# A change to a kernel

A Trainium2 kernel in Tile. Each change is traced through the code before it is run; then its result is given, and at the end why.

## The inputs

From the reference program:

~~~python
kernel_name = 'mk_decoder_preln_d1_seqx_r4_e13d2f'
~~~

The reference program's inputs, by name, type and shape:

~~~text
x: float32 [32, 256, 256]
ctx_1024: float32 [32, 77, 256]
mask_Bx1xSxS2_bk0: bool [32, 1, 256, 77]
L0_attn_Wq: float32 [256, 128]
L0_attn_Wk: float32 [256, 128]
L0_attn_Wv: float32 [256, 256]
L0_attn_Ws: float32 [256, 256]
L0_attn_Wg: float32 [256, 256]
L0_attn_Wo: float32 [256, 256]
L0_attn_qconv_w: float32 [128, 1, 4]
L0_attn_kconv_w: float32 [128, 1, 4]
L0_attn_vconv_w: float32 [256, 1, 4]
L0_attn_gnorm_w: float32 [64]
L0_xattn_W_q: float32 [256, 256]
L0_xattn_W_k: float32 [256, 256]
L0_xattn_W_v: float32 [256, 256]
L0_xattn_W_proj: float32 [256, 256]
L0_xattn_b_proj: float32 [256]
L0_ffn_gate_w: float32 [256, 8]
L0_ffn_Wu: float32 [8, 256, 64]
L0_ffn_Wv: float32 [8, 256, 64]
L0_ffn_Wo: float32 [8, 64, 256]
~~~

## The kernel

This version passes the check below. Parts that the changes do not touch are left out, as marked.

~~~python
import heapq
from collections import defaultdict
from contextlib import ExitStack
import concourse.bass as bass
import concourse.tile as tile
from concourse import mybir
from concourse.bass import ts
from concourse._compat import with_exitstack
F32 = mybir.dt.float32
U8 = mybir.dt.uint8
AF = mybir.ActivationFunctionType
ALU = mybir.AluOpType
AX = mybir.AxisListType
PSUM = bass.MemoryType.PSUM
P = 128
EPS = 1e-5
NEG = -1e10
H, HK, HV, M = 4, 32, 64, 64
ROPE_BASE = 10000.0
XH, XD = 16, 16
QH, NQ = 4, 4
NB, KB = 3, 103
KR = 112
NE, R = 8, 64
C_ID = 0
C_MASK = C_ID + P
C_COS = C_MASK + 3 * P
C_SIN = C_COS + 256
C_BLK = C_SIN + 256
C_REV = C_BLK + QH
C_END = C_REV + NE
PE, DVE, ACT, POOL, SP = "PE", "DVE", "ACT", "POOL", "SP"
RANK_SELF, RANK_CROSS, RANK_EXPERTS = 0.0, -1.0, 3.0
HOP = {PE: 150.0, DVE: 40.0, ACT: 40.0, POOL: 80.0, SP: 60.0}
TAIL = {PE: 170.0, DVE: 80.0, ACT: 105.0, POOL: 40.0}
ISSUE, LANDING = 500.0, 2500.0
def rows128(count, columns):
    return 10 + count * max(2 * columns, 260) / 2.4
def turns(count):
    return count * 109.0
def dve(columns, each=1.17):
    return each * columns
def act(columns, pointer=False):
    return 75 + 0.82 * columns + (80 if pointer else 0)
def pool(columns, each=1.78):
    return 80 + each * columns
CAUSAL, APPLY, AV = 850.0, 800.0, 1000.0
EACH = 190.0
class Event:
    time = None
class Buffer:
    def __init__(self, flow, tag, slot, uses):
        self.flow, self.tag, self.slot, self.uses, self.until = flow, tag, slot, uses, 0.0
        self.tile = None
    def drop(self, at=None):
        self.until = max(self.until, self.flow.finish if at is None else at)
        self.uses -= 1
        if not self.uses:
            self.flow.give(self)
class Take:
    def __init__(self, tag, uses=1):
        self.tag, self.uses = tag, uses
class Flow:
    def __init__(self, slots):
        self.slots = {tag: [(0.0, i) for i in range(n)] for tag, n in slots.items()}
        self.banks = [0.0] * slots["bank"]
        self.free = defaultdict(float)
        self.busy = defaultdict(float)
        self.threads = []
        self.finish = 0.0
        self.count = 0
    def start(self, rank, part):
        self.count += 1
        thread = [rank, self.count, self.finish, part, None, None]
        thread[4] = next(part)
        self.threads.append(thread)
        self.threads.sort(key=lambda t: t[:2])
    def event(self):
        return Event()
    def set(self, event, at=None):
        event.time = self.finish if at is None else at
    def resume(self, thread, value=None):
        self.finish = thread[2]
        try:
            thread[4] = thread[3].send(value)
        except StopIteration:
            self.threads.remove(thread)
    def give(self, buffer):
        if buffer.tag == "bank":
            self.banks[buffer.slot] = buffer.until
        elif buffer.tag == "bank2":
            self.banks[2 * buffer.slot] = self.banks[2 * buffer.slot + 1] = buffer.until
        else:
            heapq.heappush(self.slots[buffer.tag], (buffer.until, buffer.slot))
    def bank(self, tag, hold=False):
        banks = self.banks
        if tag == "bank":
# ... lines 98 to 114 left out
    def settle(self):
        moved = True
        while moved:
            moved = False
            for thread in list(self.threads):
# ... lines 120 to 124 left out
                elif isinstance(wish, Take) and self.slots[wish.tag]:
# ... lines 126 to 128 left out
                    moved = True
    def run(self):
        while True:
            self.settle()
            if not self.threads:
                return
            best = None
            for thread in self.threads:
                if isinstance(thread[4], tuple):
                    engine = thread[4][0]
                    hop = 0.0 if engine == thread[5] else HOP[engine]
                    begin = max(thread[2] + hop, self.free[engine])
                    if len(thread[4]) > 2:
                        got = self.bank(thread[4][2])
                        if not got:
                            continue
                        begin = max(begin, got[0] + HOP[engine])
                    if best is None or begin < best[0]:
                        best = begin, thread
            assert best, "every thread waits"
            begin, thread = best
            engine, ns = thread[4][:2]
            self.free[engine] = begin + ns
            self.busy[engine] += ns
            thread[2] = begin + ns + TAIL.get(engine, 0.0)
            thread[5] = engine
            if engine == SP:
                landing = Event()
                landing.time = begin + ns + LANDING
                self.resume(thread, landing)
            elif len(thread[4]) > 2:
                tag = thread[4][2]
                self.resume(thread, Buffer(self, tag, self.bank(tag, True)[1], 1))
            else:
                self.resume(thread)
@with_exitstack
def decoder_layer(
# ... lines 166 to 181 left out
    xwkT,
    xwvT,
    xwpT,
    bproj,
    gate_w,
    ewu,
    ewv,
    ewo,
    consts,
    out,
):
    nc = tc.nc
    B, T, D = x.shape
    S2 = ctxT.shape[2]
    ND = D // P
    NTT = T // P
    assert (T, D) == (256, 256) and B % 2 == 0
    const = ctx.enter_context(tc.tile_pool(name="const", bufs=1))
    work = ctx.enter_context(tc.tile_pool(name="work", bufs=1))
    small = ctx.enter_context(tc.tile_pool(name="small", bufs=6))
    dram = ctx.enter_context(
        tc.tile_pool(name="dram", bufs=2, space=bass.MemoryType.DRAM)
    )
    psum = ctx.enter_context(tc.tile_pool(name="psum", bufs=1, space=PSUM))
    TOK = [P, NTT, D]
    FEA = [P, ND, T]
    shapes = {
        "bank": (8, [P, 512]), "bank2": (0, [P, 2, 512]), "f": (35, TOK),
        "x": (8, TOK), "cx": (3, [P, ND, S2]), "mk": (3, [P, NTT, S2], U8),
        "h": TOK, "hT_a": FEA, "hT_x": FEA, "hT_e": (1, [P, ND, 2 * T]),
        "y": FEA, "th": FEA, "y2": FEA, "rp": FEA, "qk": FEA,
        "v": TOK, "E": TOK, "ET": FEA, "Rz": FEA, "cp": (4, [P, 2, 3 * P]),
        "okT": FEA, "ok": [P, NTT * H, M], "WT": FEA, "gate": [P, NTT * H, HV],
        "QT": FEA, "Kb": (2, [P, ND, QH, S2]), "V": (1, [S2, NQ, QH * XD]), "Vb": (2, [KR, NQ, NB, QH * XD]),
        "cap": (2, [P, NTT, S2]), "s": (3, [P, XH * S2 + 1]), "eT": (4, [KB, NB, NTT, P]),
        "ao": FEA,
        "esT": (1, [P, NE * R // P, 2 * T]), "wB": (1, [P, 2, 2 * T]), "e_th": [P, 2 * T],
    }
    flow = Flow({tag: s[0] for tag, s in shapes.items() if isinstance(s, tuple)})
    pairs = [psum.tile([P, 2, 512], F32, name=f"pair{i}", bufs=1) for i in range(4)]
    def take(tag, uses=1, name=None):
        shape = shapes[tag]
        kind = tag if isinstance(shape, tuple) else "f"
        buf = yield Take(kind, uses)
        dtype = F32
        if kind == tag:
            dtype = shape[2] if len(shape) > 2 else F32
            shape = shape[1]
        buf.tile = work.tile(
            shape, dtype, tag=f"{kind}{buf.slot}", name=name or tag, bufs=1
        )
        return buf
    def fill(tag, ns):
        buf = yield PE, ns, tag
        buf.tile = pairs[buf.slot] if tag == "bank2" else pairs[buf.slot // 2][:, buf.slot % 2, :]
        return buf
    def more(buf, ns):
        if buf is None:
            return (yield from fill("bank", ns))
        yield PE, ns
        return buf
    cst = const.tile([P, C_END], F32, name="cst")
    ident = cst[:, C_ID : C_ID + P]
    tri = cst[:, C_MASK : C_MASK + P]
    ones = cst[:, C_MASK + P : C_MASK + 2 * P]
    cos = cst[:, C_COS : C_COS + T]
    sin = cst[:, C_SIN : C_SIN + T]
    blk4 = cst[:, C_BLK : C_BLK + QH]
    rev = cst[:, C_REV : C_REV + NE]
    xs, kept = {}, {}
    loaded = [flow.event() for _ in range(B)]
    given = [flow.event() for _ in range(B)]
    attended = [flow.event() for _ in range(B)]
    crossed = [flow.event() for _ in range(B)]
    def fetch_x(n):
        buf = yield from take("x", name="xs")
        yield SP, ISSUE
        xs[n] = buf
        nc.sync.dma_start(out=buf.tile, in_=x[n].rearrange("(t p) d -> p t d", p=P))
        flow.set(loaded[n], flow.finish + 2 * LANDING)
    def fetch_all():
        for n in range(1, B):
            yield from fetch_x(n)
    def fetch_context(n):
        if n >= 3:
            yield attended[n - 3]
        cx = yield from take("cx", 2)
        mk = yield from take("mk")
        yield SP, 2 * ISSUE
        nc.sync.dma_start(out=cx.tile, in_=ctxT[n].rearrange("(c p) k -> p c k", p=P))
        nc.sync.dma_start(out=mk.tile, in_=mask[n, 0].rearrange("(t p) k -> p t k", p=P))
        kept[n] = cx, mk
        flow.set(given[n], flow.finish + LANDING)
    flow.start(0, fetch_x(0))
    flow.run()
    nc.sync.dma_start(out=cst, in_=consts)
    def weight(w, name):
        t = const.tile([P, w.shape[0] // P, w.shape[1]], F32, name=name)
        nc.sync.dma_start(out=t, in_=w.rearrange("(c p) n -> p c n", p=P))
        return t
    wq_s, wk_s = weight(wq, "wq_s"), weight(wk, "wk_s")
    conv = const.tile([P, 4, 4], F32, name="conv")
    nc.sync.dma_start(out=conv[:, 0, :], in_=qconv.rearrange("p o k -> p (o k)"))
    nc.sync.dma_start(out=conv[:, 1, :], in_=kconv.rearrange("p o k -> p (o k)"))
    nc.sync.dma_start(
        out=conv[:, 2:4, :], in_=vconv.rearrange("(c p) o k -> p c (o k)", p=P)
    )
    ws_s, wv_s = weight(ws, "ws_s"), weight(wv, "wv_s")
    wg_s, wo_s = weight(wg, "wg_s"), weight(wo, "wo_s")
    gn = const.tile([P, 1], F32, name="gn")
    for i in range(P // HV):
        nc.sync.dma_start(
            out=gn[i * HV : (i + 1) * HV, :], in_=gnorm.rearrange("(v o) -> v o", o=1)
        )
    xq_s, xk_s = weight(xwqT, "xq_s"), weight(xwkT, "xk_s")
    xv_s, xp_s = weight(xwvT, "xv_s"), weight(xwpT, "xp_s")
    bp = const.tile([P, D], F32, name="bp")
    nc.sync.dma_start(
        out=bp, in_=bproj.rearrange("(o d) -> o d", o=1).to_broadcast([P, D])
    )
    gate_s = weight(gate_w, "gate_s")
    eu_s = const.tile([P, ND, NE, R], F32, name="eu_s")
    ev_s = const.tile([P, ND, NE, R], F32, name="ev_s")
    for c in range(ND):
        nc.sync.dma_start(out=eu_s[:, c], in_=ewu[:, ts(c, P), :].rearrange("e p r -> p e r"))
        nc.sync.dma_start(out=ev_s[:, c], in_=ewv[:, ts(c, P), :].rearrange("e p r -> p e r"))
    NEC = NE * R // P
    eo_s = const.tile([P, NEC, D], F32, name="eo_s")
    nc.sync.dma_start(
        out=eo_s, in_=ewo.rearrange("e r d -> (e r) d").rearrange("(c p) d -> p c d", p=P)
    )
    mhalf = const.tile([P, NTT * H], F32, name="mhalf")
    nc.vector.memset(mhalf, -0.5)
    nc.vector.tensor_scalar(wo_s, wo_s, gn, 0.5, ALU.mult, ALU.mult)
    def halves(ps):
        return ps.rearrange("p (t n) -> p t n", t=2)
    def rsqrt(var, n, scale):
        t = small.tile([P, n], F32, tag=f"rs_t{n}", name="rs_t")
        r = small.tile([P, n], F32, tag=f"rs_r{n}", name="rs_r")
        yield DVE, 80
        nc.vector.tensor_scalar(t, var, scale, EPS, ALU.mult, ALU.add)
        yield POOL, 400 + 155 * n
        nc.gpsimd.tensor_tensor(r, t, mhalf[:, :n], ALU.pow)
        return r
    def turn_to(src, tag, done):
        ps = yield from fill("bank", turns(4))
        pv = halves(ps.tile)
        for c in range(ND):
            for t in range(2):
                nc.tensor.transpose(pv[:, c, ts(t, P)], src[:, t, ts(c, P)], ident)
        done.drop()
        return ps, pv
    def layernorm_T(xt, hT):
        st = small.tile([P, NTT, 6], F32, tag="ln_st", name="ln_st")
        mv = small.tile([P, NTT, 2], F32, tag="ln_mv", name="ln_mv")
        for t in range(NTT):
            yield DVE, 530
            nc.vector.bn_stats(st[:, t, :], xt[:, t, :])
            nc.vector.bn_aggr(mv[:, t, :], st[:, t, :])
        rstd = yield from rsqrt(mv[:, :, 1], NTT, 1.0)
        off = small.tile([P, NTT], F32, tag="ln_off", name="ln_off")
        yield DVE, 80
        nc.vector.scalar_tensor_tensor(off, mv[:, :, 0], -1.0, rstd, ALU.mult, ALU.mult)
        h = yield from take("h", name="ln_h")
        for t in range(NTT):
            yield ACT, act(D) + 160
            nc.scalar.activation(
                h.tile[:, t, :], xt[:, t, :], AF.Identity, bias=off[:, t : t + 1],
                scale=rstd[:, t : t + 1],
            )
        ps, pv = yield from turn_to(h.tile, "hT_ps", h)
        yield ACT, act(512)
        nc.scalar.copy(hT, pv)
        ps.drop()
    def project_T(hT, w, c, ps):
        for d in range(ND):
            nc.tensor.matmul(
                ps, lhsT=w[:, d, ts(c, P)], rhs=hT[:, d, :],
                start=(d == 0), stop=(d == ND - 1),
            )
    def project(hT, w, pv):
        n = w.shape[1]
        for t in range(NTT):
            for d in range(n):
                nc.tensor.matmul(
                    pv[:, t, :], lhsT=hT[:, d, ts(t, P)], rhs=w[:, d, :],
                    start=(d == 0), stop=(d == n - 1),
                )
    def causal_products(lhs, rhs, rows):
        ps = yield from fill("bank2", CAUSAL)
        for first, last, i0, t0 in ((0, 2 * P, 0, 0), (2 * P, 3 * P, P, P)):
# ... lines 373 to 379 left out
        nc.scalar.copy(a.tile[:, :, P : 2 * P], ps.tile[:, :, P : 2 * P])
        yield DVE, dve(4 * P)
        ends = [
            t[:, :, : 3 * P].rearrange("p u (a n) -> p u a n", n=P)[:, :, ::2]
            for t in (a.tile, ps.tile)
        ]
        nc.vector.tensor_tensor(
            ends[0], ends[1], tri.unsqueeze(1).unsqueeze(1).to_broadcast([P, 2, 2, P]), ALU.mult,
        )
        ps.drop()
        return a
    def causal_apply_T(a, v, c, pv):
        for i, first, last, t0 in ((0, 0, 2 * P, 0), (1, 2 * P, 3 * P, P)):
            for u in range(2):
                h = 2 * c + u
                nc.tensor.matmul(
                    pv[64 * u : 64 * u + 64, c, t0:], lhsT=v[:, i, h * M : (h + 1) * M],
                    rhs=a[:, u, first:last], start=(i == 0), stop=(i == 1),
                )
    def self_attention(n):
        rank = RANK_SELF + n
        yield loaded[n]
        xt = xs[n].tile
        hT = yield from take("hT_a", 4)
        yield from layernorm_T(xt, hT.tile)
        ready = [flow.event() for _ in range(2)]
        prods = [None, None]
        normed, valued, gated = flow.event(), flow.event(), flow.event()
        slots, values, gate = {}, {}, {}
        def conv_silu2(ws_, ks, name):
            ps = None
            for u, (w, c) in enumerate(ws_):
                ps = yield from more(ps, rows128(4, T))
                px = halves(ps.tile)
                project_T(hT.tile, w, c, px[:, u, :])
            hT.drop()
            y = yield from take("y")
            for u in range(2):
                yield ACT, act(T, True)
                nc.scalar.activation(
                    y.tile[:, u], px[:, u], AF.Copy, scale=conv[:, ks[u], 3:4]
                )
                for s in range(1, 4):
                    yield DVE, dve(T, 1.5)
                    nc.vector.scalar_tensor_tensor(
                        y.tile[:, u, s:], px[:, u, : T - s],
                        conv[:, ks[u], 3 - s : 4 - s], y.tile[:, u, s:], ALU.mult, ALU.add,
                    )
            ps.drop()
            th = yield from take("th")
            yield ACT, act(512)
            nc.scalar.activation(th.tile, y.tile, AF.Tanh, scale=0.5)
            y2 = yield from take("y2", name=name)
            yield DVE, dve(512)
            nc.vector.scalar_tensor_tensor(y2.tile, th.tile, 1.0, y.tile, ALU.add, ALU.mult)
            th.drop()
            y.drop()
            return y2
        SWAP = [(i + HK // 2) % HK for i in range(HK)]
        def queries_keys():
            y2 = yield from conv_silu2(((wq_s, 0), (wk_s, 0)), (0, 1), "cv_qk")
            y2.uses = 2
            yr = yield from take("rp")
            yield DVE, dve(512)
            nc.vector.stream_shuffle(yr.tile, y2.tile, SWAP)
            y2.drop()
            qk = yield from take("qk")
            yield POOL, pool(512, 2.3)
            nc.gpsimd.tensor_tensor(
                qk.tile, y2.tile, cos.unsqueeze(1).to_broadcast(FEA), ALU.mult
            )
            y2.drop()
            yield DVE, dve(512)
            nc.vector.tensor_tensor(
                yr.tile, yr.tile, sin.unsqueeze(1).to_broadcast(FEA), ALU.mult
            )
            yield POOL, pool(512, 2.3)
            nc.gpsimd.tensor_tensor(qk.tile, qk.tile, yr.tile, ALU.add)
            yr.drop()
            for c in range(2):
                rows = [slice(i * HK, (i + 1) * HK) for i in (2 * c, 2 * c + 1)]
                prods[c] = yield from causal_products(qk.tile[:, 1, :], qk.tile[:, 0, :], rows)
                flow.set(ready[c])
            qk.drop()
        def value():
            y2 = yield from conv_silu2(((wv_s, 0), (wv_s, 1)), (2, 3), "cv_v")
            ps = yield from fill("bank", turns(4))
            pv = halves(ps.tile)
            for t in range(NTT):
                for c in range(ND):
                    nc.tensor.transpose(pv[:, t, ts(c, P)], y2.tile[:, c, ts(t, P)], ident)
            y2.drop()
            values["v"] = v = yield from take("v")
            yield ACT, act(512)
            nc.scalar.activation(v.tile, pv, AF.Copy, scale=0.5)
            ps.drop()
            flow.set(valued)
        def slot_weights():
            ps = yield from fill("bank", rows128(8, 256))
            pv = halves(ps.tile)
            project(hT.tile, ws_s, pv)
            hT.drop()
            slots["E"] = E = yield from take("E", 2)
            yield DVE, dve(512)
            nc.vector.tensor_scalar(E.tile, pv, -32.0, 32.0, ALU.max, ALU.min)
            ps.drop()
            yield ACT, act(512)
            nc.scalar.activation(E.tile, E.tile, AF.Exp)
            ps, pv = yield from turn_to(E.tile, "ET_ps", E)
            slots["ET"] = ET = yield from take("ET")
            yield ACT, act(512)
            nc.scalar.copy(ET.tile, pv)
            ps.drop()
            slots["Rz"] = Rz = yield from take("Rz", name="RzT")
            for c in range(ND):
                yield DVE, 800
                nc.vector.tensor_tensor_scan(
                    Rz.tile[:, c, :], ones[:, :1].to_broadcast([P, T]), ET.tile[:, c, :],
                    0.0, ALU.mult, ALU.add,
                )
            for c in range(ND):
                yield DVE, dve(T, 6.5)
                nc.vector.reciprocal(Rz.tile[:, c, :], Rz.tile[:, c, :])
            flow.set(normed)
        def output_gate():
            ps = yield from fill("bank", rows128(8, 256))
            project(hT.tile, wg_s, halves(ps.tile))
            hT.drop()
            pv = ps.tile.rearrange("p (a v) -> p a v", v=HV)
            gate["g"] = g = yield from take("gate")
            yield ACT, act(512)
            nc.scalar.activation(g.tile, pv, AF.Tanh, scale=0.5)
            yield DVE, dve(512)
            nc.vector.scalar_tensor_tensor(g.tile, g.tile, 1.0, pv, ALU.add, ALU.mult)
            ps.drop()
            flow.set(gated)
        flow.start(rank, slot_weights())
        flow.start(rank, queries_keys())
        flow.start(rank + 0.1, value())
        flow.start(rank + 0.2, output_gate())
        yield ready[0]
        ps = None
        for c in range(ND):
            yield ready[c]
            ps = yield from more(ps, APPLY)
# ... lines 525 to 541 left out
        mx = small.tile([P, NTT * H], F32, tag="ok_mx", name="ok_mx")
        sm = small.tile([P, NTT * H], F32, tag="ok_sm", name="ok_sm")
        rs = small.tile([P, NTT * H], F32, tag="ok_rs", name="ok_rs")
# ... lines 545 to 562 left out
        WT = yield from take("WT")
# ... lines 564 to 567 left out
        rows = [slice(i * M, (i + 1) * M) for i in range(2)]
# ... lines 569 to 585 left out
        ps, pv = yield from turn_to(ovT.tile, "o_ps", ovT)
        po = ps.tile.rearrange("p (a v) -> p a v", v=HV)
        sq = yield from take("rp", name="sq")
        sqv = sq.tile.rearrange("p t (h v) -> p (t h) v", v=HV)
        ss = small.tile([P, NTT * H], F32, tag="o_ss", name="o_ss")
        for i in range(NTT * H):
            yield ACT, EACH + 0.84 * HV
            nc.scalar.activation(
                sqv[:, i, :], po[:, i, :], AF.Square, accum_out=ss[:, i : i + 1]
# ... lines 595 to 597 left out
        ob = yield from take("ok", name="o")
        yield DVE, dve(512)
        nc.vector.tensor_tensor(ob.tile, po, gate["g"].tile, ALU.mult)
        ps.drop()
        gate["g"].drop()
        rstd = yield from rsqrt(ss, NTT * H, 1.0 / HV)
        yield POOL, pool(512)
        nc.gpsimd.tensor_tensor(
            ob.tile, ob.tile, rstd.unsqueeze(2).to_broadcast([P, NTT * H, HV]), ALU.mult
        )
        ps, pv = yield from turn_to(
            ob.tile.rearrange("p (t h) v -> p t (h v)", t=NTT), "oT_ps", ob
        )
        oT = yield from take("WT", name="oT")
        yield ACT, act(512)
        nc.scalar.copy(oT.tile, pv)
        ps.drop()
        ps = yield from fill("bank", rows128(8, 256))
        project(oT.tile, wo_s, halves(ps.tile))
        oT.drop()
        yield DVE, dve(512)
        nc.vector.tensor_tensor(xt, halves(ps.tile), xt, ALU.add)
        ps.drop()
        flow.set(attended[n])
    starts = [KB * i for i in range(NB)]
    WIDE = NB * KB
    assert WIDE == QH * S2 + 1
    spread_v = [
        dram.tile([-(-(NQ * WIDE + KR - KB) * QH * XD // P) * P], F32, name=f"spread_v{i}", bufs=1)
        for i in range(2)
    ]
    def clear():
        n = spread_v[0].shape[0] // P
        buf = yield from take("cp", name="zeros")
        zeros = buf.tile.rearrange("p u n -> p (u n)")[:, :n]
        yield POOL, pool(n)
        nc.gpsimd.memset(zeros, 0.0)
        landed = yield SP, 2 * ISSUE
        for d in spread_v:
            nc.sync.dma_start(out=d.rearrange("(p n) -> p n", p=P), in_=zeros)
        buf.drop(landed.time)
    def diagonal(d):
        step = S2 * QH * XD + XD
        return d[: NQ * QH * step].rearrange("(h s) -> h s", s=step)[
            :, : S2 * QH * XD
        ].rearrange("h (k n) -> k h n", n=QH * XD)[:, :, :XD]
    def blocks(d):
        n = QH * XD
        return bass.AP(
            tensor=d.tensor, offset=d.offset, ap=[[n, KR], [KB * n, NQ * NB], [1, n]]
        )
    def cross_attention(n):
        rank = RANK_CROSS + n
        turned_in, keyed, capped = flow.event(), flow.event(), flow.event()
        made = {}
        def context():
            yield given[n]
            cx, mk = kept.pop(n)
            ps = yield from fill("bank", rows128(8, S2))
            pk = ps.tile[:, : ND * S2].rearrange("p (c k) -> p c k", c=ND)
            for c in range(ND):
                project_T(cx.tile, xk_s, c, pk[:, c, :])
            cx.drop()
            made["K"] = Kb = yield from take("Kb")
            yield DVE, dve(616)
            nc.vector.tensor_tensor(
                Kb.tile,
                pk.unsqueeze(2).to_broadcast([P, ND, QH, S2]),
                blk4.unsqueeze(1).unsqueeze(3).to_broadcast([P, ND, QH, S2]),
                ALU.mult,
            )
            ps.drop()
            flow.set(keyed)
            made["cap"] = cap = yield from take("cap")
            yield DVE, 150
            nc.vector.tensor_scalar(
                cap.tile, mk.tile, 3e38, NEG, ALU.mult, ALU.add
            )
            mk.drop()
            flow.set(capped)
            ps = yield from fill("bank", rows128(4, 256))
            for d in range(ND):
                nc.tensor.matmul(
                    ps.tile[:S2, :D], lhsT=cx.tile[:, d, :], rhs=xv_s[:, d, :],
                    start=(d == 0), stop=(d == ND - 1),
                )
            cx.drop()
            V = yield from take("V")
            yield ACT, act(256)
            nc.scalar.copy(V.tile.rearrange("k q n -> k (q n)"), ps.tile[:S2, :D])
            ps.drop()
            d = spread_v[n % 2]
            landed = yield SP, ISSUE
            nc.sync.dma_start(
                out=diagonal(d), in_=V.tile.rearrange("k q (h n) -> k (q h) n", n=XD)
            )
            V.drop(landed.time)
            yield landed
            made["V"] = Vb = yield from take("Vb")
            landed = yield SP, ISSUE
            nc.sync.dma_start(
                out=Vb.tile.rearrange("k q i n -> k (q i) n"),
                in_=blocks(d),
            )
            flow.set(turned_in, landed.time)
        yield attended[n]
        flow.start(rank, context())
        xt = xs[n].tile
        hT = yield from take("hT_x")
        yield from layernorm_T(xt, hT.tile)
        ps = None
        for c in range(ND):
            ps = yield from more(ps, rows128(4, 256))
            pq = halves(ps.tile)
            project_T(hT.tile, xq_s, c, pq[:, c, :])
        hT.drop()
        QT = yield from take("QT", NTT)
# ... lines 715 to 720 left out
        Kb.uses = cap.uses = NTT
        s, weighted = [None] * NTT, [flow.event() for _ in range(NTT)]
        def weights(t):
            s[t] = buf = yield from take("s", NQ)
            sv = buf.tile[:, : XH * S2].rearrange("p (h k) -> p h k", k=S2)
            yield POOL, 60
            nc.gpsimd.memset(buf.tile[:, XH * S2 :], 0.0)
            for c in range(ND):
                ps = yield from fill("bank2", 620)
                for u in range(2):
                    half = slice(64 * u, 64 * u + 64)
                    nc.tensor.matmul(
                        ps.tile[:, u, : QH * S2], lhsT=QT.tile[half, c, ts(t, P)],
                        rhs=Kb.tile[half, c].rearrange("p h k -> p (h k)"),
                        start=True, stop=True,
                    )
                yield DVE, dve(2 * QH * S2)
                nc.vector.tensor_tensor(
                    sv[:, 8 * c : 8 * c + 8, :].rearrange("p (q h) k -> p q h k", q=2),
                    ps.tile[:, :, : QH * S2].rearrange("p q (h k) -> p q h k", k=S2),
                    cap.tile[:, t, :].unsqueeze(1).unsqueeze(1).to_broadcast([P, 2, QH, S2]),
                    ALU.min,
                )
                ps.drop()
            QT.drop()
            Kb.drop()
            cap.drop()
            mx = small.tile([P, XH], F32, tag="s_mx", name="s_mx")
            sm = small.tile([P, XH], F32, tag="s_sm", name="s_sm")
            rs = small.tile([P, XH], F32, tag="s_rs", name="s_rs")
            yield DVE, dve(XH * S2, 1.09)
            nc.vector.tensor_reduce(mx, sv, AX.X, ALU.max, negate=True)
            for h in range(XH):
                yield ACT, EACH + 0.84 * S2
                nc.scalar.activation(
                    sv[:, h, :], sv[:, h, :], AF.Exp, bias=mx[:, h : h + 1],
                    accum_out=sm[:, h : h + 1],
                )
            yield DVE, 150
            nc.vector.reciprocal(rs, sm)
            yield POOL, pool(XH * S2, 1.73)
            nc.gpsimd.tensor_tensor(
                sv, sv, rs.unsqueeze(2).to_broadcast([P, XH, S2]), ALU.mult
            )
            flow.set(weighted[t])
        for t in range(NTT):
            flow.start(rank + 0.1 * t, weights(t))
        yield POOL, pool(512, 2.2)
        nc.gpsimd.tensor_tensor(xt, xt, bp.unsqueeze(1).to_broadcast(TOK), ALU.add)
        for t in range(NTT):
            yield weighted[t]
        e = []
        for q in range(NQ):
            ps = yield from fill("bank2", turns(NB * NTT))
            flat = ps.tile.rearrange("p a n -> p (a n)")[:KB, : NB * NTT * P]
            pe = flat.rearrange("k (i t q) -> k i t q", i=NB, t=NTT)
            for i in range(NB):
                for t in range(NTT):
                    first = q * QH * S2 + starts[i]
                    nc.tensor.transpose(pe[:, i, t, :], s[t].tile[:, first : first + KB], ident)
            for t in range(NTT):
                s[t].drop()
# ... lines 783 to 789 left out
        ps = None
        for c in range(ND):
            ps = yield from more(ps, AV)
            pa = halves(ps.tile)
# ... lines 794 to 808 left out
        ps.drop()
        ps = yield from fill("bank", rows128(8, 256))
        project(ao.tile, xp_s, halves(ps.tile))
        ao.drop()
        yield DVE, dve(512)
        nc.vector.tensor_tensor(xt, halves(ps.tile), xt, ALU.add)
        ps.drop()
        flow.set(crossed[n])
    J = 2 * NTT
    def experts(n):
        rank = RANK_EXPERTS + n
        hT = yield from take("hT_e")
        for b in range(2):
            yield crossed[n + b]
            yield from layernorm_T(xs[n + b].tile, hT.tile[:, :, b * T : (b + 1) * T])
        def row(tag, k=NE):
            return small.tile([P, J, k], F32, tag=tag, name=tag, bufs=2)
        def wide(a):
            return a.to_broadcast([P, J, NE])
        ps = yield from fill("bank", rows128(4 * J, NE))
        pl = ps.tile[:, : J * NE].rearrange("p (j e) -> p j e", e=NE)
        for j in range(J):
            for d in range(ND):
                nc.tensor.matmul(
                    pl[:, j, :], lhsT=hT.tile[:, d, ts(j, P)], rhs=gate_s[:, d, :],
                    start=(d == 0), stop=(d == ND - 1),
                )
        lg = row("lg")
        yield ACT, act(J * NE)
        nc.scalar.copy(lg, pl)
        ps.drop()
        revb = rev.unsqueeze(1).to_broadcast([P, J, NE])
        def top(l, k):
            m = row(f"tp_m{k}", 1)
            hot = row(f"tp_h{k}")
            first = row(f"tp_f{k}", 1)
            yield DVE, 130
            nc.vector.tensor_reduce(m, l, AX.X, ALU.max)
            yield DVE, 130
            nc.vector.tensor_tensor(hot, l, wide(m), ALU.is_equal)
# ... lines 849 to 884 left out
        wd = dram.tile([NE, 2 * T], F32, tag="wd", name="wd")
        landed = yield SP, ISSUE
# ... lines 887 to 892 left out
        def spread_weights(c):
            wB[c] = wB[c + 1] = buf = yield from take("wB", 2)
            yield spread
            landed = yield SP, 2 * ISSUE
            n = P // R
            for i in range(n):
                nc.sync.dma_start(
                    out=buf.tile[i * R : (i + 1) * R],
                    in_=wd.rearrange("(c i) t -> i c t", i=n)[i, c : c + 2]
                    .unsqueeze(0).to_broadcast([R, 2, 2 * T]),
                )
            flow.set(there[c], landed.time)
            flow.set(there[c + 1], landed.time)
        def chunk(c, done):
            pu = yield from fill("bank", rows128(4, 512))
            project_T(hT.tile, eu_s.rearrange("p d e r -> p d (e r)"), c, pu.tile)
            th = yield from take("e_th")
            yield ACT, act(512)
            nc.scalar.activation(th.tile, pu.tile, AF.Tanh, scale=0.5)
            yield DVE, dve(512)
            nc.vector.scalar_tensor_tensor(th.tile, th.tile, 1.0, pu.tile, ALU.add, ALU.mult)
            pu.drop()
            pv = yield from fill("bank", rows128(4, 512))
            project_T(hT.tile, ev_s.rearrange("p d e r -> p d (e r)"), c, pv.tile)
            hT.drop()
            yield DVE, dve(512)
            nc.vector.tensor_tensor(th.tile, th.tile, pv.tile, ALU.mult)
            pv.drop()
            yield there[c]
            yield POOL, pool(512, 2.3)
            nc.gpsimd.tensor_tensor(sT.tile[:, c, :], th.tile, wB[c].tile[:, c % 2], ALU.mult)
            th.drop()
            wB[c].drop()
            flow.set(done)
        done = [flow.event() for _ in range(NEC)]
        wB, there = {}, [flow.event() for _ in range(NEC)]
        for c in range(0, NEC, 2):
            flow.start(rank, spread_weights(c))
        for c in range(NEC):
            flow.start(rank + 0.01 * c, chunk(c, done[c]))
        for c in range(NEC):
            yield done[c]
        sT.uses = 2
        for b in range(2):
            ps = None
            for t in range(NTT):
                ps = yield from more(ps, rows128(2 * NEC, 256))
                for d in range(NEC):
                    nc.tensor.matmul(
                        halves(ps.tile)[:, t, :], lhsT=sT.tile[:, d, ts(NTT * b + t, P)],
                        rhs=eo_s[:, d, :], start=(d == 0), stop=(d == NEC - 1),
                    )
            sT.drop()
            xt = xs[n + b].tile
            yield DVE, dve(512)
            nc.vector.tensor_tensor(xt, halves(ps.tile), xt, ALU.add)
            ps.drop()
            landed = yield SP, ISSUE
            nc.sync.dma_start(out=out[n + b].rearrange("(t p) d -> p t d", p=P), in_=xt)
            xs[n + b].drop(landed.time)
    def attentions(first):
        for n in range(first, B, 3):
            yield from self_attention(n)
    def crossings(first):
        for n in range(first, B, 2):
            yield from fetch_context(n)
            yield from cross_attention(n)
    def all_experts():
        for n in range(0, B, 2):
            yield from experts(n)
    with tc.manual_schedule():
        flow.start(0, clear())
        flow.start(0, fetch_all())
        for i in range(3):
            flow.start(0, attentions(i))
        for i in range(2):
            flow.start(0, crossings(i))
        flow.start(0, all_experts())
        flow.run()
def _constants():
    import numpy as np
    c = np.zeros((P, C_END), np.float32)
    p = np.arange(P)
    c[:, C_ID : C_ID + P] = np.eye(P)
    tri = (p[None, :] >= p[:, None]).astype(np.float32)
    c[:, C_MASK : C_MASK + 3 * P] = np.concatenate([tri, np.ones((P, P), np.float32), tri], 1)
    half = HK // 2
    f32 = np.float32
    inv = f32(1.0) / f32(ROPE_BASE) ** (np.arange(0, HK, 2, dtype=f32) / f32(HK))
    ang = (np.arange(256, dtype=f32)[None, :] * inv[p % half][:, None]).astype(f32)
    c[:, C_COS : C_COS + 256] = np.cos(ang)
    c[:, C_SIN : C_SIN + 256] = np.where(p % HK < half, -1, 1)[:, None] * np.sin(ang)
    c[p, C_BLK + p % 64 // XD] = 1.0
    c[:, C_REV : C_REV + NE] = NE - np.arange(NE)
    return c
_IN = [
    "x", "ctx_1024", "mask_Bx1xSxS2_bk0",
# ... lines 990 to 994 left out
_TRANSPOSED = {
    "ctx_1024", "L0_xattn_W_q", "L0_xattn_W_k", "L0_xattn_W_v", "L0_xattn_W_proj",
}
def kernel(**inputs):
# ... lines 999 to 1003 left out
    def given(name, a):
        a = np.ascontiguousarray(a)
        arrays[name] = a
        args.append(
            nc.dram_tensor(name, a.shape, mybir.dt.from_np(a.dtype), kind="ExternalInput").ap()
        )
# ... lines 1010 to 1015 left out
    shape = np.asarray(inputs["x"]).shape
    args.append(nc.dram_tensor("out_0_dram", shape, F32, kind="ExternalOutput").ap())
# ... lines 1018 to 1022 left out
~~~

## The check

Each version is built for the chip and then run in the instruction-level simulator with its race detector on. The run must end, and the outputs must be finite and agree with the reference within bounds. A version can fail by a data race, a semaphore race, a deadlock, NaN or inf, wrong values, a read of memory that it has not written, or a refusal by the build. The simulator fills memory that was never written with NaN and refuses most reads of bytes that still belong to an earlier tile. Tile gives a tile its slot at its first write; tiles of one tag take their slots in the order in which the code first writes them, while other ready work may be reordered; a deadlock over slots is found when the kernel is built.

## Change 1, to the kernel above

~~~diff
--- before.py
+++ after.py
@@ -1,4 +1,5 @@
 import heapq
+import math
 from collections import defaultdict
 from contextlib import ExitStack
 import concourse.bass as bass
@@ -33,7 +34,8 @@
 RANK_SELF, RANK_CROSS, RANK_EXPERTS = 0.0, -1.0, 3.0
 HOP = {PE: 150.0, DVE: 40.0, ACT: 40.0, POOL: 80.0, SP: 60.0}
 TAIL = {PE: 170.0, DVE: 80.0, ACT: 105.0, POOL: 40.0}
-ISSUE, LANDING = 500.0, 2500.0
+ISSUE, LANDING, WIRE = 500.0, 2500.0, 200.0
+ATTENTIONS, CROSSINGS = 5, 3
 def rows128(count, columns):
     return 10 + count * max(2 * columns, 260) / 2.4
 def turns(count):
@@ -253,15 +255,16 @@
     given = [flow.event() for _ in range(B)]
     attended = [flow.event() for _ in range(B)]
     crossed = [flow.event() for _ in range(B)]
+    wire = [0.0]
+    def arrival(nbytes):
+        wire[0] = max(wire[0], flow.finish) + nbytes / WIRE
+        return wire[0] + LANDING
     def fetch_x(n):
         buf = yield from take("x", name="xs")
         yield SP, ISSUE
         xs[n] = buf
         nc.sync.dma_start(out=buf.tile, in_=x[n].rearrange("(t p) d -> p t d", p=P))
-        flow.set(loaded[n], flow.finish + 2 * LANDING)
-    def fetch_all():
-        for n in range(1, B):
-            yield from fetch_x(n)
+        flow.set(loaded[n], arrival(4 * P * NTT * D))
     def fetch_context(n):
         if n >= 3:
             yield attended[n - 3]
@@ -271,48 +274,88 @@
         nc.sync.dma_start(out=cx.tile, in_=ctxT[n].rearrange("(c p) k -> p c k", p=P))
         nc.sync.dma_start(out=mk.tile, in_=mask[n, 0].rearrange("(t p) k -> p t k", p=P))
         kept[n] = cx, mk
-        flow.set(given[n], flow.finish + LANDING)
-    flow.start(0, fetch_x(0))
-    flow.run()
-    nc.sync.dma_start(out=cst, in_=consts)
-    def weight(w, name):
+        flow.set(given[n], arrival(4 * P * ND * S2))
+    def rows(w, name):
         t = const.tile([P, w.shape[0] // P, w.shape[1]], F32, name=name)
-        nc.sync.dma_start(out=t, in_=w.rearrange("(c p) n -> p c n", p=P))
-        return t
-    wq_s, wk_s = weight(wq, "wq_s"), weight(wk, "wk_s")
+        return t, w.rearrange("(c p) n -> p c n", p=P)
+    wq_s, wq = rows(wq, "wq_s")
+    wk_s, wk = rows(wk, "wk_s")
+    ws_s, ws = rows(ws, "ws_s")
+    wv_s, wv = rows(wv, "wv_s")
+    wg_s, wg = rows(wg, "wg_s")
+    wo_s, wo = rows(wo, "wo_s")
+    xq_s, xwqT = rows(xwqT, "xq_s")
+    xk_s, xwkT = rows(xwkT, "xk_s")
+    xv_s, xwvT = rows(xwvT, "xv_s")
+    xp_s, xwpT = rows(xwpT, "xp_s")
+    gate_s, gate_w = rows(gate_w, "gate_s")
     conv = const.tile([P, 4, 4], F32, name="conv")
-    nc.sync.dma_start(out=conv[:, 0, :], in_=qconv.rearrange("p o k -> p (o k)"))
-    nc.sync.dma_start(out=conv[:, 1, :], in_=kconv.rearrange("p o k -> p (o k)"))
-    nc.sync.dma_start(
-        out=conv[:, 2:4, :], in_=vconv.rearrange("(c p) o k -> p c (o k)", p=P)
-    )
-    ws_s, wv_s = weight(ws, "ws_s"), weight(wv, "wv_s")
-    wg_s, wo_s = weight(wg, "wg_s"), weight(wo, "wo_s")
     gn = const.tile([P, 1], F32, name="gn")
-    for i in range(P // HV):
-        nc.sync.dma_start(
-            out=gn[i * HV : (i + 1) * HV, :], in_=gnorm.rearrange("(v o) -> v o", o=1)
-        )
-    xq_s, xk_s = weight(xwqT, "xq_s"), weight(xwkT, "xk_s")
-    xv_s, xp_s = weight(xwvT, "xv_s"), weight(xwpT, "xp_s")
     bp = const.tile([P, D], F32, name="bp")
-    nc.sync.dma_start(
-        out=bp, in_=bproj.rearrange("(o d) -> o d", o=1).to_broadcast([P, D])
-    )
-    gate_s = weight(gate_w, "gate_s")
+    mhalf = const.tile([P, NTT * H], F32, name="mhalf")
+    NEC = NE * R // P
     eu_s = const.tile([P, ND, NE, R], F32, name="eu_s")
     ev_s = const.tile([P, ND, NE, R], F32, name="ev_s")
-    for c in range(ND):
-        nc.sync.dma_start(out=eu_s[:, c], in_=ewu[:, ts(c, P), :].rearrange("e p r -> p e r"))
-        nc.sync.dma_start(out=ev_s[:, c], in_=ewv[:, ts(c, P), :].rearrange("e p r -> p e r"))
-    NEC = NE * R // P
     eo_s = const.tile([P, NEC, D], F32, name="eo_s")
-    nc.sync.dma_start(
-        out=eo_s, in_=ewo.rearrange("e r d -> (e r) d").rearrange("(c p) d -> p c d", p=P)
-    )
-    mhalf = const.tile([P, NTT * H], F32, name="mhalf")
-    nc.vector.memset(mhalf, -0.5)
-    nc.vector.tensor_scalar(wo_s, wo_s, gn, 0.5, ALU.mult, ALU.mult)
+    names = "id s q k v conv table g xk xv o xq xp bp gate experts"
+    have = {name: flow.event() for name in names.split()}
+    def loads():
+        def load(name, *pairs, each=ISSUE):
+            n = 0
+            for to, source in pairs:
+                yield SP, each
+                nc.sync.dma_start(out=to, in_=source)
+                n += 4 * math.prod(to.shape)
+            flow.set(have[name], arrival(n))
+        nc.vector.memset(mhalf, -0.5)
+        yield from fetch_x(0)
+        yield from load("id", (ident, consts[:, C_ID : C_ID + P]))
+        yield from load("s", (ws_s, ws))
+        yield from load("q", (wq_s, wq))
+        yield from load("k", (wk_s, wk))
+        yield from load(
+            "conv",
+            (conv[:, 0, :], qconv.rearrange("p o k -> p (o k)")),
+            (conv[:, 1, :], kconv.rearrange("p o k -> p (o k)")),
+            (conv[:, 2:4, :], vconv.rearrange("(c p) o k -> p c (o k)", p=P)),
+        )
+        yield from load("table", (cst[:, C_MASK:], consts[:, C_MASK:]))
+        yield from fetch_x(1)
+        yield from load("v", (wv_s, wv))
+        yield from load("g", (wg_s, wg))
+        yield from fetch_x(2)
+        flow.start(0, crossings(0))
+        yield from load("xk", (xk_s, xwkT))
+        yield from load("xv", (xv_s, xwvT))
+        yield from load(
+            "o", (wo_s, wo),
+            *[(gn[i * HV : (i + 1) * HV, :], gnorm.rearrange("(v o) -> v o", o=1)) for i in range(P // HV)],
+        )
+        yield have["o"]
+        yield DVE, dve(512)
+        nc.vector.tensor_scalar(wo_s, wo_s, gn, 0.5, ALU.mult, ALU.mult)
+        yield from load("xq", (xq_s, xwqT))
+        yield from load("xp", (xp_s, xwpT))
+        yield from load(
+            "bp", (bp, bproj.rearrange("(o d) -> o d", o=1).to_broadcast([P, D]))
+        )
+        flow.start(0, clear())
+        for i in range(1, CROSSINGS):
+            flow.start(0, crossings(i))
+        for n in range(3, ATTENTIONS):
+            yield from fetch_x(n)
+        yield from load("gate", (gate_s, gate_w))
+        yield from load(
+            "experts",
+            *[
+                (to[:, c], source[:, ts(c, P), :].rearrange("e p r -> p e r"))
+                for c in range(ND) for to, source in ((eu_s, ewu), (ev_s, ewv))
+            ],
+            (eo_s, ewo.rearrange("e r d -> (e r) d").rearrange("(c p) d -> p c d", p=P)),
+            each=3 * ISSUE,
+        )
+        for n in range(max(3, ATTENTIONS), B):
+            yield from fetch_x(n)
     def halves(ps):
         return ps.rearrange("p (t n) -> p t n", t=2)
     def rsqrt(var, n, scale):
@@ -399,6 +442,7 @@
     def self_attention(n):
         rank = RANK_SELF + n
         yield loaded[n]
+        yield have["id"]
         xt = xs[n].tile
         hT = yield from take("hT_a", 4)
         yield from layernorm_T(xt, hT.tile)
@@ -407,6 +451,7 @@
         normed, valued, gated = flow.event(), flow.event(), flow.event()
         slots, values, gate = {}, {}, {}
         def conv_silu2(ws_, ks, name):
+            yield have["conv"]
             ps = None
             for u, (w, c) in enumerate(ws_):
                 ps = yield from more(ps, rows128(4, T))
@@ -437,7 +482,9 @@
             return y2
         SWAP = [(i + HK // 2) % HK for i in range(HK)]
         def queries_keys():
+            yield have["k"]
             y2 = yield from conv_silu2(((wq_s, 0), (wk_s, 0)), (0, 1), "cv_qk")
+            yield have["table"]
             y2.uses = 2
             yr = yield from take("rp")
             yield DVE, dve(512)
@@ -462,6 +509,7 @@
                 flow.set(ready[c])
             qk.drop()
         def value():
+            yield have["v"]
             y2 = yield from conv_silu2(((wv_s, 0), (wv_s, 1)), (2, 3), "cv_v")
             ps = yield from fill("bank", turns(4))
             pv = halves(ps.tile)
@@ -475,6 +523,7 @@
             ps.drop()
             flow.set(valued)
         def slot_weights():
+            yield have["s"]
             ps = yield from fill("bank", rows128(8, 256))
             pv = halves(ps.tile)
             project(hT.tile, ws_s, pv)
@@ -502,6 +551,7 @@
                 nc.vector.reciprocal(Rz.tile[:, c, :], Rz.tile[:, c, :])
             flow.set(normed)
         def output_gate():
+            yield have["g"]
             ps = yield from fill("bank", rows128(8, 256))
             project(hT.tile, wg_s, halves(ps.tile))
             hT.drop()
@@ -608,6 +658,7 @@
         ps, pv = yield from turn_to(
             ob.tile.rearrange("p (t h) v -> p t (h v)", t=NTT), "oT_ps", ob
         )
+        yield have["o"]
         oT = yield from take("WT", name="oT")
         yield ACT, act(512)
         nc.scalar.copy(oT.tile, pv)
@@ -652,6 +703,7 @@
         made = {}
         def context():
             yield given[n]
+            yield have["xv"]
             cx, mk = kept.pop(n)
             ps = yield from fill("bank", rows128(8, S2))
             pk = ps.tile[:, : ND * S2].rearrange("p (c k) -> p c k", c=ND)
@@ -700,8 +752,9 @@
                 in_=blocks(d),
             )
             flow.set(turned_in, landed.time)
+        flow.start(rank, context())
         yield attended[n]
-        flow.start(rank, context())
+        yield have["xq"]
         xt = xs[n].tile
         hT = yield from take("hT_x")
         yield from layernorm_T(xt, hT.tile)
@@ -763,6 +816,7 @@
                 sv, sv, rs.unsqueeze(2).to_broadcast([P, XH, S2]), ALU.mult
             )
             flow.set(weighted[t])
+        yield have["bp"]
         for t in range(NTT):
             flow.start(rank + 0.1 * t, weights(t))
         yield POOL, pool(512, 2.2)
@@ -821,6 +875,7 @@
         for b in range(2):
             yield crossed[n + b]
             yield from layernorm_T(xs[n + b].tile, hT.tile[:, :, b * T : (b + 1) * T])
+        yield have["gate"]
         def row(tag, k=NE):
             return small.tile([P, J, k], F32, tag=tag, name=tag, bufs=2)
         def wide(a):
@@ -928,6 +983,7 @@
         wB, there = {}, [flow.event() for _ in range(NEC)]
         for c in range(0, NEC, 2):
             flow.start(rank, spread_weights(c))
+        yield have["experts"]
         for c in range(NEC):
             flow.start(rank + 0.01 * c, chunk(c, done[c]))
         for c in range(NEC):
@@ -951,22 +1007,19 @@
             nc.sync.dma_start(out=out[n + b].rearrange("(t p) d -> p t d", p=P), in_=xt)
             xs[n + b].drop(landed.time)
     def attentions(first):
-        for n in range(first, B, 3):
+        for n in range(first, B, ATTENTIONS):
             yield from self_attention(n)
     def crossings(first):
-        for n in range(first, B, 2):
+        for n in range(first, B, CROSSINGS):
             yield from fetch_context(n)
             yield from cross_attention(n)
     def all_experts():
         for n in range(0, B, 2):
             yield from experts(n)
     with tc.manual_schedule():
-        flow.start(0, clear())
-        flow.start(0, fetch_all())
-        for i in range(3):
+        flow.start(0, loads())
+        for i in range(ATTENTIONS):
             flow.start(0, attentions(i))
-        for i in range(2):
-            flow.start(0, crossings(i))
         flow.start(0, all_experts())
         flow.run()
 def _constants():
~~~

### Trace

1. Hunks in order.
 - `WIRE`, `ATTENTIONS = 5`, `CROSSINGS = 3` and `import math` are added.
 - `arrival` models one shared wire. It sets `loaded` and `given`; `fetch_all` goes.
 - `weight` becomes `rows`, which only makes the tile and rebinds the source. The DMAs, `fetch_x`, the `wo_s` scaling, `clear` and the starts of `crossings` move into the thread `loads()`, with one event per `load` in `have`.
 - Waits on `have[...]` are added in self attention, cross attention and experts.
 - In `cross_attention`, `flow.start(rank, context())` moves above `yield attended[n]`.
 - Attentions stride by 5 and crossings by 3. `loads` starts first.

2. Names and syntax. `wq_s, wq = rows(wq, "wq_s")` evaluates the old `wq` first. The inner `rows = [...]` lists are local to other functions. `clear` and `crossings` are defined below `loads`, but its body runs only from `flow.start` at the end. Starred pairs before another positional argument and a keyword are legal Python. Shapes and DMA patterns match those removed, except that `consts` is now loaded in two column slices. These close.

3. Is each constant emitted before its first reader?
 - `ident`: `have["id"]`.
 - `wq_s`: `have["k"]`, set after q.
 - `xk_s` and `blk4`: `have["xv"]`, set after xk and table.
 - `xp_s`: `have["bp"]`, set after xp.
 - `rev`: `have["gate"]`.
 - `ones` in `slot_weights` has only `have["s"]`. By the printed model the table DMA issues on SP during 4000–4500. `have["s"]` lands at x0 1810.7, id 2138, s 3449, plus 2500, so about 5949. The scan comes later still, so the table is already emitted.

4. `wo_s` is scaled in `loads` after `yield have["o"]` with one DVE op. The reader `project(oT.tile, wo_s, ...)` waits on the same event, then needs an ACT copy and a PE slot, at the far end of self attention 0. That chain first waits for the table at about 9.6 us and then runs many long ops, so it arrives well after 18.8 us. No early read appears.

5. Slots with five attentions and three crossings. The four `cp` slots serve up to five attentions plus `clear`. Whether an attention keeps its first `cp` while asking for its second depends on left-out lines (525–541). No deadlock is claimed.

6. `spread_v` has two buffers and three crossings now. Can context n+2 write `spread_v[n % 2]` before context n reads it? Context 2 must first take `Kb`, whose two slots belong to contexts 0 and 1 until the `weights` of one of them finish. Context 0's read waits only for its own landing and a free `Vb`. In the usual order the read is emitted first.

7. The other user of `spread_v` is `clear`, which zeroes both buffers. `diagonal(d)` writes only 16 of each 64 columns, while `blocks(d)` reads whole 64-wide rows. The zeroing must therefore be emitted before context 0's write. Formerly `clear` started first and `context()` waited for `attended[n]`. Now `crossings(0)` starts after x2, `clear` starts only after bp, and the context no longer waits for attention. What orders them? No event does, so the printed cost model decides.

8. SP times for `loads`: x0 500, id 1000, s 1500, q 2000, k 2500, conv 4000, table 4500, x1 5000, v 5500, g 6000, x2 6500, xk 7000, xv 7500, o 9000. `crossings(0)` loses SP ties to `loads` (same rank, later count), so its context fetch takes 9000–10000. Wire: k 4760, conv 4801, table 7125, x1 8436, v 9747, g 11057, x2 12368, xk 13679, xv 14990, o 16303, cx 16697. So `have["o"]` is about 18803 and `given[0]` about 19197.

9. `clear`, without contention: DVE scaling begins 18843, ends 19442, thread at 19522. SP then does xq 20082, xp 20582, bp 21082, and `clear` starts. Its buffer is (4·309 + 9)·64/128 = 622.5, rounded up to 623 columns. The POOL op costs about 1189, so the thread is ready for SP near 22451.

10. Context 0, without contention: PE from 19347 to 20224, DVE to 21154, cap DVE to 21384, PE to 22477, ACT to 22972. Its `landed = yield SP, ISSUE` is ready near 23137. On readiness alone `clear` leads by 0.7 us, so SP itself must be followed.

11. After bp, `loads` continues: x3 21082–21582, x4 to 22082, gate to 22582 (it begins at 22082, before `clear` is ready at 22451). At 22582 `loads` wants its first expert DMA and `clear` wants SP, both with begin 22582. `if best is None or begin < best[0]` keeps the first thread in the list, which is sorted by rank and count. `loads` has rank 0 and a lower count than `clear`, so `loads` wins. The same tie returns after each of five expert DMAs of `each=3 * ISSUE`, up to about 30082, and any further x loads that find slots follow.

12. Context 0 has rank `RANK_CROSS + 0`, which is −1, ahead of `loads`. At 24082 it ties and wins, and the diagonal DMA is emitted. It is issued by 24582 and lands at 27082. `Vb` is free, so the `blocks(d)` DMA wins SP at 27082 or the next slot near 28.6 us. `clear` is still waiting at about 30 us.

13. Does contention rescue it? A late DVE scaling moves `loads`, bp and `clear` together: `clear` is ready at least 1369 after bp, gate begins at bp + 1000, and the tie recurs at bp + 1500. A busy POOL or an occupied `cp` only makes `clear` later. Context 0 wins ties, so each of its five stages waits mostly for one running op. Reaching past 30 us would take about 7 us of waiting before its write. The event handling in `settle` is partly left out; this rests on waits resuming at the event time, as the printed `event.time` suggests.

14. Consequence: Tile follows emission order, so the first `blocks` read of `spread_v[0]` precedes the zeroing. Columns outside the diagonal of each row, and the tail rows, were never written and hold NaN. They enter `Vb`, and the AV product sums over them; a zero weight times NaN stays NaN. Had the clear fallen between write and read, batch 0's V would be zeros instead, giving finite wrong values.

15. Weighing. Renames, weight waits and `wo_s` close. The lost order between `clear` and context 0 is met first on the schedule the model gives, and the scheduling is fixed at build time, so it does not vary from run to run. The expected symptom is NaN from the unzeroed DRAM carried through `Vb`. A flagged unwritten read is the next likeliest form, then wrong values. The forecast is a failure with NaN.

Verdict before the run: it produces NaN or inf (chance of passing: 17 in 100).

### Result

The version produced NaN or inf.

~~~text
NonfiniteError: spread_v0_92 has 64720 nan elements, 75.24181547619048%
~~~

## Trying a fix

Steps 7 to 14 found it: `blocks(d)` reads `spread_v0` before `clear`. The view holds 112·12·64 = 86016 elements; 1344 − 4 − 9 = 1331 rows carry 16 diagonal values, leaving 64720 NaN. Step 3's `ones` likewise lacks its `table` event.

~~~diff
--- before.py
+++ after.py
@@ -325,4 +325,5 @@
         yield from load("g", (wg_s, wg))
         yield from fetch_x(2)
+        yield from clear()
         flow.start(0, crossings(0))
         yield from load("xk", (xk_s, xwkT))
@@ -340,5 +341,4 @@
             "bp", (bp, bproj.rearrange("(o d) -> o d", o=1).to_broadcast([P, D]))
         )
-        flow.start(0, clear())
         for i in range(1, CROSSINGS):
             flow.start(0, crossings(i))
@@ -540,4 +540,5 @@
             nc.scalar.copy(ET.tile, pv)
             ps.drop()
+            yield have["table"]
             slots["Rz"] = Rz = yield from take("Rz", name="RzT")
             for c in range(ND):
~~~

Both zeroing DMAs are now emitted before any crossing thread exists, so every diagonal write and block read follows them whatever the modelled costs. The `cp` slot is taken before products can start and is given back. Later loads shift, which may alter slot contention; five attentions over four `cp` slots and three contexts over two spread buffers remain the risks. A pass is likely. Chance of passing: 84 in 100.

The patched version passed the check.

The pass confirms that zeroing before any crossing starts removes the NaN; the patched version was not run on a chip. The inline `yield from clear()` cures the fault. It gives up overlap: `loads` issues no further weight until the zeroing DMAs are emitted. The `have["table"]` hunk was not tested alone. The `wo_s` scaling is another place to mend: its reader shares `have["o"]` but no event follows the scaling.

## Why change 1 failed

`diagonal(d)` fills only part of what `blocks(d)` reads, so the read is sound only if the clear is emitted first. The rule comes from the code. In the kernel before change 1, `clear()` started first and `context()` waited for `attended[n]`; in change 1 no event took their place.

A chip would likely be harmed too (not run; the AV lines are left out): stale DRAM there that is not zero would spoil the AV product wherever it meets a nonzero softmax weight.

The trace in hindsight. Step 7 found the cause and steps 9 to 12 decided it.

Steps 3 and 8: "x0 1810.7" and "x0 500" omit the 60 ns first hop to SP; the values are 1870.7 and 560. What follows on SP and the wire shifts alike, so the order stands.

Step 12: "wins SP at 27082 or the next slot near 28.6 us" is false. On the trace's own base, expert DMAs fill 24582 to 27582, so the read begins at 27582.

Step 11: "up to about 30082" leaves out context 0's two issues of 500 ns, which go between the expert DMAs; on the same base the last one ends at 31082. `clear` only waits longer.

Steps 14 and 15 expected the NaN to show after passing through `Vb`. The message names `spread_v0` itself, so the NaN was caught at the `blocks(d)` read.

Step 6: "until the `weights` of one of them finish" is too late a time. Each `weights(t)` calls `Kb.drop()` after its score products and before the softmax, and the second drop frees the slot. No event puts context 0's read before context 2's write of the same buffer, in the patched version either; the modelled order does.

Step 5's doubt over `cp` slots and step 13's over `settle` rested on left-out lines. Both builds finished, and the patched version passed with five attentions on four `cp` slots and three crossings on two spread buffers, so no second fault showed.

To carry over. When a change moves a one-time clear of a scratch buffer or frees its user from an earlier wait, look for an event or a program order that puts the clear before the first partial write; thread start order in a cost-model scheduler is not one.
